# A change to a kernel

A Trainium2 kernel in raw Bass. Each change is traced through the code before it is run; then its result is given, and at the end why.

## The inputs

From the reference program:

~~~python
kernel_name = 'mk_xattn_seq_d4_seqx_r4_0c6d8c'
~~~

The reference program's inputs, by name, type and shape:

~~~text
x: float32 [2, 1024, 256]
ctx_1024: float32 [2, 77, 256]
mask_1xS2_bf0: bool [1, 77]
L0_xattn_norm1_scale: float32 [256]
L0_xattn_norm2_scale: float32 [256]
L0_xattn_Wq: float32 [256, 256]
L0_xattn_bq: float32 [256]
L0_xattn_Wk: float32 [256, 256]
L0_xattn_bk: float32 [256]
L0_xattn_Wv: float32 [256, 256]
L0_xattn_bv: float32 [256]
L0_xattn_Wz: float32 [256, 256]
L0_xattn_bz: float32 [256]
L0_xattn_Wgz: float32 [256, 256]
L0_xattn_bgz: float32 [256]
L0_xattn_Wgh: float32 [256, 256]
L0_xattn_bgh: float32 [256]
L0_xattn_Wg1: float32 [256, 64]
L0_xattn_bg1: float32 [64]
L0_xattn_Wg2: float32 [64, 256]
L0_xattn_bg2: float32 [256]
L0_xattn_Wgc1: float32 [256, 64]
L0_xattn_bgc1: float32 [64]
L0_xattn_Wgc2: float32 [64, 256]
L0_xattn_bgc2: float32 [256]
L0_xattn_Awq: float32 [256, 256]
L0_xattn_abq: float32 [256]
L0_xattn_Awk: float32 [256, 256]
L0_xattn_abk: float32 [256]
L0_xattn_Awv: float32 [256, 256]
L0_xattn_abv: float32 [256]
L0_xattn_Awo: float32 [256, 256]
L0_xattn_abo: float32 [256]
L0_xattn_Wf1: float32 [256, 1024]
L0_xattn_bf1: float32 [1024]
L0_xattn_Wf2: float32 [1024, 256]
L0_xattn_bf2: float32 [256]
L1_xattn_norm1_w: float32 [256]
L1_xattn_norm1_b: float32 [256]
L1_xattn_norm2_w: float32 [256]
L1_xattn_norm2_b: float32 [256]
L1_xattn_norm3_w: float32 [256]
L1_xattn_norm3_b: float32 [256]
L1_xattn_gamma1: float32 [256]
L1_xattn_gamma2: float32 [256]
L1_xattn_fc1_w: float32 [4, 256]
L1_xattn_fc1_b: float32 [4]
L1_xattn_fc2_w: float32 [256, 4]
L1_xattn_fc2_b: float32 [256]
L2_xattn_Wq: float32 [256, 256]
L2_xattn_bq: float32 [256]
L2_xattn_Wk: float32 [256, 256]
L2_xattn_bk: float32 [256]
L2_xattn_Wv: float32 [256, 256]
L2_xattn_bv: float32 [256]
L2_xattn_Wo: float32 [256, 256]
L2_xattn_ln_gamma: float32 [256]
L2_xattn_ln_beta: float32 [256]
L3_xattn_m_norm_w: float32 [256]
L3_xattn_in_proj_w: float32 [256, 1288]
L3_xattn_conv_w: float32 [768, 4]
L3_xattn_conv_b: float32 [768]
L3_xattn_dt_bias: float32 [8]
L3_xattn_A_log: float32 [8]
L3_xattn_D_skip: float32 [8]
L3_xattn_gnorm_w: float32 [512]
L3_xattn_out_proj_w: float32 [512, 256]
L3_xattn_ca_ln_w: float32 [256]
L3_xattn_ca_ln_b: float32 [256]
L3_xattn_Wq: float32 [256, 256]
L3_xattn_Wk: float32 [256, 256]
L3_xattn_Wv: float32 [256, 256]
L3_xattn_Wo: float32 [256, 256]
~~~

## The kernel

This version passes the check below. Parts that the changes do not touch are left out, as marked.

~~~python
from contextlib import ExitStack
import numpy as np
import concourse.bass as bass
from concourse import mybir
F32 = mybir.dt.float32
BF16 = mybir.dt.bfloat16
I32 = mybir.dt.int32
U8 = mybir.dt.uint8
ALU = mybir.AluOpType
ACT = mybir.ActivationFunctionType
AX = mybir.AxisListType
P = 128
B, S, D, M = 2, 1024, 256, 77
DC = D // P
T = 512
J = S // T
SUB = T // P
MP = 96
SLOTS = 8
HALF = 4 * M
FF = 1024
DQ = D // 4
DI, DS, HM, PD = 512, 128, 8, 64
XBC = (DI + 2 * DS) // P
TAPS = 4
HEADS0, HEADS2, HEADS3 = 8, 16, 8
SWEEPS_BF, SWEEPS_F = 3, 3
FALLBACK_TEST = ALU.is_lt
TOL = 2.0 ** -19
# ... lines 30 to 54 left out
CONST = {"ident": (0, 128), "mean": (128, 256), "last": (256, 384), "m32": (384, 388), "m16": (388, 396),
         "future": (396, 524), "ones": (524, 652), "eps6": (652, 653), "eps5": (653, 654), "den": (654, 660)}
NCONST = 660
# ... lines 58 to 60 left out
    def put(name, v):
        c[:, CONST[name][0]:CONST[name][1]] = v
# ... lines 63 to 72 left out
    rows = np.zeros((8, HM * P + T), np.float32)
# ... lines 74 to 76 left out
def xattn_stack_kernel(nc, xT, ctxT, mask, vecs, m0, m1, m2, rows6, consts, rowconsts, outT):
    vcol, nvec, mats, sizes = layout()
    with ExitStack() as ctx:
        def sb(name, shape, dt=F32):
            return ctx.enter_context(nc.sbuf_tensor(name, shape, dt))
        sems = {}
        SHARED = (
# ... lines 84 to 99 left out
        before, home = {}, {}
        for group in SHARED:
            n = 0
            for name, comes in group:
                before[name], home[name] = n, "_".join(g[0] for g in group)
                n += comes
        STARTED = {"vector": ("opg", "x1", "utok", "x3", "x4", "y", "xh"), "scalar": ("yy",), "gpsimd": ("u5x", "u6x", "wx")}
        for names in STARTED.values():
            for name in names:
                before[name] = 1
        def begin(eng, engine):
            for name in STARTED[engine]:
                eng.sem_inc(sem(name), 1)
        def sem(name):
            name = home.get(name, name)
            if name not in sems:
                sems[name] = ctx.enter_context(nc.semaphore(name))
            return sems[name]
        def after(name, n):
            return sem(name), n + before.get(name, 0)
        X = sb("X", [P, DC, B, S])
        CX = sb("CX", [P, DC, B * M])
        CN = sb("CN", [P, NCONST])
        RC = sb("RC", [8, HM * P + T])
        VC = sb("VC", [P, nvec])
        WA = sb("WA", [P, sizes[0]])
        WB = sb("WB", [P, sizes[2]])
        R6 = WA[0:6, sizes[1]:sizes[1] + 5 * D].rearrange("p (a n) -> p a n", a=5)
        KB = sb("KB", [P, B, 2, 2 * HALF])
        VB = sb("VB", [P, B, 2, 6, P])
        VS = sb("VS", [M, B, D])
        CB = sb("CB", [P, 32])
        MX = sb("MX", [P, B, 2, SLOTS])
        RS = sb("RS", [P, B, 2, SLOTS])
        ARENA = 26640
        AR = sb("AR", [P, ARENA])
        ps = ctx.enter_context(nc.psum_tensor("ps", [P, 8, 512], F32))
        def cn(name, rows=P):
            return CN[0:rows, CONST[name][0]:CONST[name][1]]
        def v(name, k=0):
            return VC[:, vcol[name][0] + k:vcol[name][0] + k + 1]
        def w(name, chunks):
            which, lo, hi = mats[name]
            return (WA, WA, WB)[which][:, lo:hi].rearrange("p (c n) -> p c n", c=chunks)
        class Carver:
            def __init__(self, at=0):
                self.at = at
            def take(self, *shape, parts=P):
                n = int(np.prod(shape))
                a = AR[0:parts, self.at:self.at + n]
                self.at += n
                assert self.at <= ARENA, self.at
                if len(shape) == 1:
                    return a
                names = "abcdef"[:len(shape)]
                pat = "p (" + " ".join(names) + ") -> p " + " ".join(names)
                return a.rearrange(pat, **{k: s for k, s in zip(names[:-1], shape[:-1])})
        c1 = Carver()
        XN = c1.take(DC, B, S)
        H = c1.take(DC, B, J, T + 1)
        lower = c1.at
        Z = c1.take(DC, B, S)
        ZG = c1.take(DC, B, S)
        OPG = c1.take(DC, B, S)
        sweeps_at = c1.at
        UG = [[c1.take(T) for _ in range(DC)] for _ in range(B)]
        GZ = [[c1.take(T) for _ in range(DC)] for _ in range(B)]
        AA = [[c1.take(T) for _ in range(DC)] for _ in range(B)]
        HB = VB[:, :, :, :, :].rearrange("p a b c d -> p (a b c d)")[:, 0:DC * B * J * (T + 2) // 2].bitcast(BF16).rearrange(
            "p (c b j s) -> p c b j s", c=DC, b=B, j=J)
        WGB = KB[:, :, :, :].rearrange("p a b c -> p (a b c)")[:, 0:DC * D // 2].bitcast(BF16).rearrange(
            "p (c n) -> p c n", c=DC)
        OKC = sb("OKC", [P, 8])
        TOT = sb("TOT", [1, 4])
        FLAG = sb("FLAG", [1, 4], I32)
        UX = sb("UX", [P, 4, DC, B])
        c1b = Carver(sweeps_at)
        SQ = [c1b.take(DC, T) for _ in range(B)]
        RT = [c1b.take(T) for _ in range(B)]
        GG = [c1b.take(T) for _ in range(B)]
        c1c = Carver(DC * B * S)
        GB = [c1c.take(DC, T) for _ in range(B)]
        assert c1c.at <= lower
        c3 = Carver(lower)
        QS = [c3.take(DC, T) for _ in range(B)]
        PT = [c3.take(6, T) for _ in range(B)]
        ST = [c3.take(DC, T) for _ in range(B)]
        PR = [[c3.take(SLOTS, MP) for _ in range(2)] for _ in range(B)]
        XC = [c3.take(DC, T) for _ in range(B)]
        RTB = [c3.take(T) for _ in range(B)]
        FH = [[QS[b][:, k, :] if k < 2 else PT[b][:, k - 2, :] for k in range(8)] for b in range(B)]
        c4 = Carver(c3.at)
        NX = c4.take(DC, B * M)
        NXS = c4.take(DC, B * M)
        NF = c4.take(B, 4)
        FT6 = c4.take(DC, 6)
        ET6 = c4.take(DC, 6)
        UT = c4.take(B, SUB * J, 8)
        MN = c4.take(B, SUB * J)
        c4r = Carver(0)
        F6C = c4r.take(D)
        E6 = c4r.take(D)
        E1 = c4r.take(D)
        C1 = c4r.take(D)
        G6 = c4r.take(64)
        GS = c4r.take(64)
        U5 = c4r.take(B, S)
        UU = c4r.take(B, S)
        YY = c4r.take(B, S)
        assert c4r.at <= lower
        PE1 = [[PT[b][:, k, :] for k in range(4)] for b in range(B)]
        U5S = [PT[b][:, 4, :] for b in range(B)]
        U6S = [PT[b][:, 5, :] for b in range(B)]
        WU = [ST[b][:, 0, :] for b in range(B)]
        RM = [ST[b][:, 1, :] for b in range(B)]
        c7 = Carver(0)
        XBW = XBC * (T + TAPS - 1)
        xb = [c7.take(XBW) for _ in range(B)]
        XB = [a.rearrange("p (c n) -> p c n", c=XBC) for a in xb]
        CV = [c7.take(XBC, T) for _ in range(B)]
        ZS = [c7.take(SUB, DI) for _ in range(B)]
        LAM = [c7.take(T) for _ in range(B)]
        ROWS = [c7.take(T) for _ in range(B)]
        LNG = [c7.take(T) for _ in range(B)]
        RB = [c7.take(HM, P) for _ in range(B)]
        BT = [c7.take(224) for _ in range(B)]
        STATE = [c7.take(DI) for _ in range(B)]
        HIST = [c7.take(XBC, TAPS - 1) for _ in range(B)]
        XN3 = [c7.take(DC, T) for _ in range(B)]
        SSQ = c7.take(B, SUB)
        SSR = c7.take(B, SUB)
        EEN = c7.take(B, HM)
        SQ7 = [CV[b][:, 0:2, :] for b in range(B)]
        RT7 = [CV[b][:, 2, :] for b in range(B)]
        ET = [ZS[b][:, 0, :] for b in range(B)]
        DTV = [ZS[b][:, 1, :] for b in range(B)]
        DM = [xb[b][:, 0:1024].rearrange("p (h n) -> p h n", h=HM) for b in range(B)]
        XTK = [xb[b][:, 1024:1536] for b in range(B)]
        DTX = [xb[b][:, 1536:2048] for b in range(B)]
        WX = [xb[b][:, 2048:2560] for b in range(B)]
        SE = [xb[b][:, 2560:3072] for b in range(B)]
        TOT6 = sb("TOT6", [6, 2])
        MKU = sb("MKU", [P, -(-M // 4)], I32)
        KEEP = sb("KEEP", [P, M])
        NEG = sb("NEG", [P, M])
        class Chain:
            PER = 160
            def __init__(self, eng, name):
                self.eng, self.sem, self.base, self.n, self.j = eng, sem(name), 0, 0, 0
            def link(self, ins):
                self.n += 1
                ins.then_inc(self.sem, 1)
                self.eng.wait_ge(self.sem, self.j * self.PER + (self.base + self.n))
            def enter(self, j):
                self.base += self.n
                self.n, self.j = 0, j
            def turn(self):
                assert self.n < self.PER, self.n
                self.eng.sem_inc(self.sem, self.PER - self.n)
            def leave(self, trips):
                self.base += self.PER * trips
                self.n, self.j = 0, 0
        def mm(out, lhsT, rhs, first=True, last=True):
            return nc.tensor.matmul(out, lhsT, rhs, start=first, stop=last)
        def nk(j, per, k):
            return j * per + (k + 1)
        def n2(j, b):
            return nk(j, B, b)
        def tj(j):
            return bass.ds(j * T, T)
        def feat(w_, c, mo):
            return w_[:, c, mo * P:(mo + 1) * P]
        def bc(a, n, axis):
            a = a.unsqueeze(axis)
            shape = list(a.shape)
            shape[axis] = n
            return a.broadcast_to(shape)
        def bank(b, k):
            return ps[:, 4 * b + k, :]
        BS = range(B)
        vidx = {"CQb": 0, "gcb": 2, "zgb": 3, "xob": 5, "q3b": 7, "A": 9}
        def cb(name, k=0):
            return CB[:, vidx[name] + k:vidx[name] + k + 1]
        CQ = w("WqT", 2)
        CG = w("WkT", 2)
        NORMS = {"r1": 0, "r2": B * J, "cn": 2 * B * J, "l1": 2 * B * J + 1, "x3": 3 * B * J + 1, "r3": 4 * B * J + 1, "l3": 5 * B * J + 1}
        CENTRED = {"cn": 0, "l1": 1, "x3": B * J + 1, "l3": 2 * B * J + 1}
        LAYER = {"a0": 0, "a2": 1, "a3": 2}
        STEPS = {"a0": 0, "a2": 8 * J, "a3": 24 * J}
        CHUNKS = {"a0": 0, "a2": 4 * J, "a3": 8 * J}
        def norm_pe(pe, p, j, src, sq, mean, width=T, bs=BS):
            if mean:
                for b in bs:
                    pe.wait_ge(*after("norm_sum", CENTRED[p] + nk(j, len(bs), b)))
                    mm(bank(b, 0)[:, 0:width], cn("mean"), sq[b][:, 0, 0:width]).then_inc(sem("norm_mean"), 1)
            for b in bs:
                pe.wait_ge(*after("norm_sqs", NORMS[p] + nk(j, len(bs), b)))
                mm(bank(b, 1)[:, 0:width], cn("mean"), sq[b][:, 0, 0:width]).then_inc(sem("norm_ms"), 1)
        def norm_act(act, p, j, src, sq, rt, eps, mean, xc=None, width=T, bs=BS):
            for b in bs:
                if mean:
                    act.wait_ge(*after("norm_xc", CENTRED[p] + nk(j, len(bs), b)))
                nc.scalar.activation(sq[b][:, :, 0:width], xc[b][:, :, 0:width] if mean else src(b), ACT.Square).then_inc(sem("norm_sq"), 1)
            for b in bs:
                act.wait_ge(*after("norm_ms", NORMS[p] + nk(j, len(bs), b)))
                nc.scalar.activation(rt[b][:, 0:width], bank(b, 1)[:, 0:width], ACT.Sqrt, bias=cn(eps)).then_inc(sem("norm_rt"), 1)
        def norm_dve(dve, ch, p, j, src, sq, rt, out, mean, xc=None, width=T, bs=BS):
            if mean:
                for b in bs:
                    nc.vector.tensor_tensor(sq[b][:, 0, 0:width], src(b)[:, 0], src(b)[:, 1], ALU.add).then_inc(sem("norm_sum"), 1)
                for b in bs:
                    dve.wait_ge(*after("norm_mean", CENTRED[p] + nk(j, len(bs), b)))
                    nc.vector.tensor_tensor(xc[b][:, :, 0:width], src(b), bc(bank(b, 0)[:, 0:width], DC, 1), ALU.subtract).then_inc(sem("norm_xc"), 1)
            for b in bs:
                dve.wait_ge(*after("norm_sq", NORMS[p] + nk(j, len(bs), b)))
                nc.vector.tensor_tensor(sq[b][:, 0, 0:width], sq[b][:, 0, 0:width], sq[b][:, 1, 0:width], ALU.add).then_inc(sem("norm_sqs"), 1)
            for b in bs:
                dve.wait_ge(*after("norm_rt", NORMS[p] + nk(j, len(bs), b)))
                ch.link(nc.vector.reciprocal(rt[b][:, 0:width], rt[b][:, 0:width]))
                nc.vector.tensor_tensor(out(b), xc[b][:, :, 0:width] if mean else src(b), bc(rt[b][:, 0:width], DC, 1), ALU.mult).then_inc(sem("norm_xn"), 1)
        def prep_pe(pe, p, wk, wv):
            for g in range(2):
                for c in range(DC):
                    last = mm(ps[:, g, 0:B * M], feat(wk, c, g), CX[:, c, :], c == 0, c == DC - 1)
                last.then_inc(sem("kv_kp"), 1)
            for b in BS:
                for c in range(DC):
                    last = mm(ps[0:M, 2, b * D:(b + 1) * D], CX[:, c, b * M:(b + 1) * M], wv[:, c, :], c == 0, c == DC - 1)
            last.then_inc(sem("kv_vp"), 1)
        def prep_act(act, p):
            act.wait_ge(*after("kv_vp", LAYER[p] + 1))
            nc.scalar.activation(VS[:, :, :].rearrange("m b n -> m (b n)"), ps[0:M, 2, :], ACT.Copy).then_inc(sem("kv_vs"), 1)
        def prep_dve(dve, ch, p, bias, hg, masked=False):
            for g in range(2):
                dve.wait_ge(*after("kv_kp", 2 * LAYER[p] + g + 1))
                for b in BS:
                    out = KB[:, b, g, 0:hg * M].rearrange("p (h m) -> p h m", h=hg)
                    ins = nc.vector.scalar_tensor_tensor(out=out, in0=bc(ps[:, g, b * M:(b + 1) * M], hg, 1), scalar=v(bias, g) if bias else 0.0,
                                                         in1=bc(cn("m32" if hg == 4 else "m16"), M, 2), op0=ALU.add, op1=ALU.mult)
                    if masked:
                        ch.link(ins)
                        ins = nc.vector.tensor_tensor(out, out, bc(KEEP[:, :], hg, 1), ALU.mult)
                    ins.then_inc(sem("kv_kb"), 1)
        def prep_sp(sp, p, hg):
            sp.wait_ge(*after("kv_vz", LAYER[p] + 1))
            sp.wait_ge(*after("kv_vs", LAYER[p] + 1))
            width, n = P // hg, 0
            for h in range(hg):
                m = 0
                while m < M:
                    chunk, part = divmod(MP * h + m, P)
                    k = min(M - m, P - part)
                    for b in BS:
                        sp.dma_start(VB[part:part + k, b, :, chunk, h * width:(h + 1) * width],
                                     VS[m:m + k, b, :].rearrange("m (g n) -> m g n", g=2)[:, :, h * width:(h + 1) * width]
                                     ).then_inc(sem("kv_vb"), 16)
                        n += 1
                    m += k
            return n
        def pieces(hg):
            return B * sum(1 + ((MP * h) // P != (MP * h + M - 1) // P) for h in range(hg))
        def steps(units):
            return [(u, s, b) for u in range(units) for s in range(SUB) for b in BS]
# ... lines 363 to 389 left out
                        last = nc.tensor.transpose(bank(b, 2 + k // 4)[:, (k % 4) * P:(k % 4 + 1) * P], flat[:, k * P:(k + 1) * P], cn("ident"))
# ... lines 391 to 400 left out
        def ctx_at(units, k, b):
            return 2 * b + k if units == 1 else 2 * k + b
# ... lines 403 to 425 left out
        def attn_dve(dve, ch, p, j, units, masked=False):
# ... lines 427 to 456 left out
        def attn_pool(pool, p, j, units):
            seq = steps(units)
            per = len(seq)
            for n, (u, s, b) in enumerate(seq):
                k = (n // 2) % 2
                pr = PR[b][k][:, :, 0:M]
                pool.wait_ge(*after("att_ri", STEPS[p] + nk(j, per, n)))
                nc.gpsimd.tensor_tensor(pr, pr, bc(RS[:, b, k, :], M, 2), ALU.mult).then_inc(sem("att_pn"), 1)
        def lin_pe(pe, sig, j, wname_or_ap, rhs, order, ready=None):
            for b in BS:
                if ready is not None:
                    ready(b)
                for mo in range(DC):
                    for c in range(DC):
                        last = mm(bank(b, order[mo]), feat(wname_or_ap, c, mo), rhs(b, c), c == 0, c == DC - 1)
                    last.then_inc(sem(sig), 1)
        block = ctx.enter_context(nc.Block())
        def xs(b, j):
            return X[:, :, b, tj(j)]
        def cx_src(b):
            return CX[:, :, :]
        @block.sync
        def _(sp):
            sp.dma_start(VC[:, :], vecs).then_inc(sem("ld_vec"), 16)
            sp.dma_start(CN[:, :], consts).then_inc(sem("ld_cn"), 16)
            sp.dma_start(CX[:, :, :].rearrange("p c n -> p (c n)"), ctxT).then_inc(sem("ld_cx"), 16)
            a, z_ = mats["WqT"][1], mats["Awo"][2]
            sp.dma_start(WA[:, a:z_], m0[:, a:z_]).then_inc(sem("ld_w0"), 16)
            sp.dma_start(WA[:, 0:a], m0[:, 0:a]).then_inc(sem("ld_kv0"), 16)
            sp.dma_start(WA[:, z_:sizes[0]], m0[:, z_:sizes[0]]).then_inc(sem("ld_ffn"), 16)
            sp.dma_start(RC[:, :], rowconsts).then_inc(sem("ld_rc"), 16)
            sp.dma_start(WB[:, :], m2).then_inc(sem("ld_w12"), 16)
            sp.dma_start(MKU[:, :], mask.broadcast_to([P, -(-M // 4)])).then_inc(sem("ld_mask"), 16)
            prep_sp(sp, "a0", 4)
            sp.wait_ge(*after("x1", B * J))
            sp.dma_start(WA[0:6, sizes[1]:sizes[1] + 5 * D], rows6).then_inc(sem("ld_r6"), 16)
            sp.dma_start(WA[:, 0:sizes[1]], m1).then_inc(sem("ld_w3"), 16)
            prep_sp(sp, "a2", 8)
            prep_sp(sp, "a3", 4)
            with sp.Fori(0, J) as j:
                for b in BS:
                    sp.wait_ge(*after("y", n2(j, b)))
                    sp.dma_start(outT[:, :, b, tj(j)], X[:, :, b, tj(j)]).then_inc(sem("st"), 16)
            sp.wait_ge(*after("st", 16 * B * J))
        @block.gpsimd
        def _(pool):
            begin(pool, "gpsimd")
            nc.gpsimd.dma_start(X[:, :, :, :].rearrange("p c b s -> p (c b s)"), xT).then_inc(sem("ld_x"), 16)
            def products(j):
                for q in range(2 * B):
                    jj, b = q // B, q % B
                    for mo in range(DC):
                        pool.wait_ge(*after("g", nk(j, 8, 2 * q + mo)))
                        nc.gpsimd.tensor_tensor(GZ[b][mo], UG[b][mo], Z[:, mo, b, jj * T:(jj + 1) * T], ALU.mult).then_inc(sem("gz"), 1)
# ... lines 511 to 513 left out
            pool.wait_ge(*after("decided", 1))
            nc.gpsimd.memset(VB[:, :, :, :, :].rearrange("p a b c d -> p (a b c d)"), 0.0).then_inc(sem("kv_vz"), 1)
            for b in BS:
                for k in range(2):
                    nc.gpsimd.memset(PR[b][k].rearrange("p h m -> p (h m)"), 0.0).then_inc(sem("pr0"), 1)
            with pool.Fori(0, J) as j:
                attn_pool(pool, "a0", j, 1)
            pool.wait_ge(*after("x1", B * J))
            nc.gpsimd.memset(VB[:, :, :, :, :].rearrange("p a b c d -> p (a b c d)"), 0.0).then_inc(sem("kv_vz"), 1)
            for t in (UU, YY):
                nc.gpsimd.memset(t[0:33].rearrange("p b s -> p (b s)"), 0.0).then_inc(sem("uy0"), 1)
            for t in (G6, GS):
                nc.gpsimd.memset(t[0:6], 0.0).then_inc(sem("g60"), 1)
            pool.wait_ge(*after("uy0", 2))
            pool.wait_ge(*after("g60", 2))
            nc.gpsimd.memset(YY[32:33].rearrange("p b s -> p (b s)"), 1.0).then_inc(sem("y1s"), 1)
            for b in BS:
                nc.gpsimd.memset(U5S[b][0:6], 1.0).then_inc(sem("us1"), 1)
                nc.gpsimd.memset(U6S[b][0:6], 1.0).then_inc(sem("us1"), 1)
            pool.wait_ge(*after("y1s", 1))
            pool.wait_ge(*after("us1", 4))
            with pool.Fori(0, J) as j:
                for b in BS:
                    pool.wait_ge(*after("f", nk(j, 4, 2 * b + 1)))
                    pool.wait_ge(*after("ld_x", 16))
                    nc.gpsimd.tensor_copy(X[:, :, b, tj(j)], QS[b]).then_inc(sem("fx"), 1)
                for b in BS:
                    pool.wait_ge(*after("b1_ri", n2(j, b)))
                    pr = PR[b][0][:, 0:4, 0:M]
                    nc.gpsimd.tensor_tensor(pr, pr, bc(RS[:, b, 0, 0:4], M, 2), ALU.mult).then_inc(sem("b1_pn"), 1)
                for b in BS:
                    pool.wait_ge(*after("h4", n2(j, b)))
                    pool.wait_ge(*after("ld_x", 16))
                    nc.gpsimd.tensor_copy(U5[0:6, b, tj(j)], U5S[b][0:6]).then_inc(sem("u5x"), 1)
                for b in BS:
                    pool.wait_ge(*after("u6", n2(j, b)))
                    pool.wait_ge(*after("ld_x", 16))
                    nc.gpsimd.tensor_copy(UU[0:6, b, tj(j)], U6S[b][0:6]).then_inc(sem("u6x"), 1)
            pool.wait_ge(*after("x2", 4 * B))
            with pool.Fori(0, J) as j:
                attn_pool(pool, "a2", j, 2)
            pool.wait_ge(*after("x3", 4 * J))
            for b in BS:
                nc.gpsimd.memset(HIST[b].rearrange("p c n -> p (c n)"), 0.0).then_inc(sem("m0"), 1)
                nc.gpsimd.memset(STATE[b], 0.0).then_inc(sem("m0"), 1)
                nc.gpsimd.memset(ROWS[b][0:96], 0.0).then_inc(sem("m0"), 1)
                nc.gpsimd.memset(LNG[b][0:40], 0.0).then_inc(sem("m0"), 1)
                nc.gpsimd.memset(RB[b][0:40].rearrange("p h n -> p (h n)"), 0.0).then_inc(sem("m0"), 1)
            nc.gpsimd.memset(VB[:, :, :, :, :].rearrange("p a b c d -> p (a b c d)"), 0.0).then_inc(sem("kv_vz"), 1)
            pool.wait_ge(*after("m0", 10))
# ... lines 564 to 583 left out
                        nc.gpsimd.tensor_tensor(WX[b].rearrange("p (h n) -> p h n", h=HM), x3, bc(BT[b][:, P + 64:P + 72], PD, 2), ALU.mult).then_inc(sem("wx"), 1)
# ... lines 585 to 591 left out
        def _(pe):
# ... lines 593 to 636 left out
            def sweep(j, hin, wgt):
                for q in range(2 * B):
                    jj, b = q // B, q % B
                    pe.wait_ge(*after("h", nk(j, 8, 2 * q + 1)))
                    for mo in range(DC):
                        for c in range(DC):
                            last = mm(bank(b, 2 * jj + mo), wgt[:, c, mo * P:(mo + 1) * P], hin[:, c, b, jj, 0:T], c == 0, c == DC - 1)
                        last.then_inc(sem("hm"), 1)
# ... lines 645 to 704 left out
                last = nc.tensor.transpose(ps[:, 2, 8 * c:8 * c + 6], F6C[0:6, c * P:(c + 1) * P], cn("ident", 6)[:, 0:6])
# ... lines 706 to 708 left out
                last = nc.tensor.transpose(ps[:, 3, 8 * c:8 * c + 6], E6[0:6, c * P:(c + 1) * P], cn("ident", 6)[:, 0:6])
# ... lines 710 to 723 left out
            pe.wait_ge(*after("nf", 1))
            with pe.Fori(0, J) as j:
                pe.wait_ge(*after("utok", j * 8))
                pe.wait_ge(*after("yy", j * B))
                norm_pe(pe, "l1", j, None, ST, True)
                for b in BS:
                    pe.wait_ge(*after("f", nk(j, 4, 2 * b + 1)))
# ... lines 731 to 737 left out
                        last = nc.tensor.transpose(bank(b, 3)[0:M, s * P:(s + 1) * P], PR[b][0][:, s, 0:M], cn("ident"))
# ... lines 739 to 746 left out
                for b in BS:
                    pe.wait_ge(*after("wu", n2(j, b)))
                    pe.wait_ge(*after("ld_cn", 16))
                    mm(bank(b, 2)[0:64, :], cn("ones", 6)[:, 0:64], WU[b][0:6, :]).then_inc(sem("var_mm"), 1)
                for b in BS:
                    pe.wait_ge(*after("u6", n2(j, b)))
                    pe.wait_ge(*after("ld_cn", 16))
                    mm(bank(b, 3)[0:64, :], GS[0:6, :], U6S[b][0:6, :]).then_inc(sem("y_mm"), 1)
                    for s in range(SUB):
                        last = nc.tensor.transpose(bank(b, 0)[:, 8 * s:8 * s + 6], U6S[b][0:6, s * P:(s + 1) * P], cn("ident", 6)[:, 0:6])
                    last.then_inc(sem("ut_mm"), 1)
            pe.wait_ge(*after("u6x", B * J))
            pe.wait_ge(*after("yy", B * J))
            pe.wait_ge(*after("utok", 8 * J))
            for t in range(SUB * J):
                for b in BS:
                    if t >= 2:
                        pe.wait_ge(*after("mn", 2 * (t - 2) + b + 1))
                    for half in range(2):
                        last = mm(bank(b, 2 * (t % 2) + half), UU[0:6, b, t * P:(t + 1) * P], YY[0:6, b, half * T:(half + 1) * T])
                    last.then_inc(sem("p1"), 1)
            for b in BS:
                pe.wait_ge(*after("mn", 2 * (SUB * J - 1) + b + 1))
                for t in range(SUB * J):
                    last = nc.tensor.transpose(bank(b, t // 4)[0:1, (t % 4) * P:(t % 4 + 1) * P], MN[:, b, t:t + 1], cn("ident"))
                last.then_inc(sem("mr_mm"), 1)
            for half in range(2):
                for k in range(SUB * J + 1):
                    for b in BS:
                        n = (half * 8 + k) * 2 + b
                        if k < 8:
                            if k == 0 and half == 0:
                                pe.wait_ge(*after("mrow", b + 1))
                                pe.wait_ge(*after("y1s", 1))
                            if n >= 4:
                                pe.wait_ge(*after("p2e", n - 4 + 1))
                            mm(bank(b, k % 2), YY[0:33, b, k * P:(k + 1) * P], UU[0:33, b, half * T:(half + 1) * T]).then_inc(sem("p2"), 1)
                        if k >= 1:
                            pe.wait_ge(*after("p2e", n - 2 + 1))
                            if k == 1 and half == 1:
# ... lines 787 to 790 left out
                for b in BS:
                    pe.wait_ge(*after("o6", 2 * half + b + 1))
                    mm(bank(b, 3)[0:6, :], cn("den", 6), RM[b][0:6, :]).then_inc(sem("den_mm"), 1)
                for b in BS:
                    pe.wait_ge(*after("oo", 2 * half + b + 1))
# ... lines 796 to 828 left out
            with pe.Fori(0, J) as j:
# ... lines 830 to 858 left out
                for s in range(SUB):
                    for b in BS:
                        k = 2 * s + b
                        sub = slice(s * P, (s + 1) * P)
                        if s == 0:
                            pe.wait_ge(*after("xs", n2(j, b)))
                            pe.wait_ge(*after("rows", n2(j, b)))
                            pe.wait_ge(*after("zs", nk(j, 8, 6 + b)))
                        else:
                            pe.wait_ge(*after("y7", nk(j, 8, k - 2)))
                            pe.wait_ge(*after("s7", nk(j, 8, k - 2)))
                        for c in range(4):
                            last = nc.tensor.transpose(bank(b, 0)[:, c * P:(c + 1) * P], CV[b][:, c, sub], cn("ident"))
                        last.then_inc(sem("xtk_mm"), 1)
                        nc.tensor.transpose(bank(b, 1)[:, 0:P], CV[b][:, 4, sub], cn("ident"))
                        nc.tensor.transpose(bank(b, 1)[:, P:P + 96], ROWS[b][0:96, sub], cn("ident", 96)[:, 0:96])
# ... lines 875 to 880 left out
                        mm(bank(b, 1)[:, 384:392], cn("last"), BT[b][:, P + 32:P + 40]).then_inc(sem("een_mm"), 1)
# ... lines 882 to 905 left out
                            last = nc.tensor.transpose(bank(b, s % 2)[:, c * P:(c + 1) * P], ZS[b][:, s, :][:, c * P:(c + 1) * P], cn("ident"))
# ... lines 907 to 926 left out
                        last.then_inc(sem("y_mm3"), 1)
        @block.scalar
        def _(act):
            begin(act, "scalar")
            act.wait_ge(*after("ld_cn", 16))
            act.wait_ge(*after("ld_vec", 16))
            act.wait_ge(*after("ld_x", 16))
            with act.Fori(0, J) as j:
                act.wait_ge(*after("opg", j * B))
                norm_act(act, "r1", j, lambda b: xs(b, j), SQ, RT, "eps6", False)
                for b in BS:
                    for mo in range(DC):
                        act.wait_ge(*after("z_mm", nk(j, 4, 2 * b + mo)))
                        nc.scalar.activation(Z[:, mo, b, tj(j)], bank(b, 2 + mo), ACT.Identity, bias=v("bz", mo)).then_inc(sem("z"), 1)
                act.wait_ge(*after("wready", 1))
                for b in BS:
# ... lines 943 to 949 left out
            def gates(j):
                for q in range(2 * B):
                    for mo in range(DC):
                        act.wait_ge(*after("u", nk(j, 8, 2 * q + mo)))
                        nc.scalar.activation(UG[q % B][mo], UG[q % B][mo], ACT.Sigmoid).then_inc(sem("g"), 1)
# ... lines 955 to 1000 left out
            with act.Fori(0, J) as j:
# ... lines 1002 to 1011 left out
                for b in BS:
                    act.wait_ge(*after("h4_mm", n2(j, b)))
                    if j is not None:
                        act.wait_ge(*after("u5x", j * B))
                    nc.scalar.activation(U5S[b][0:4, :], bank(b, 0)[0:4, :], ACT.Gelu, bias=v("fc1b")[0:4]).then_inc(sem("h4"), 1)
                for b in BS:
                    act.wait_ge(*after("var_mm", n2(j, b)))
                    nc.scalar.activation(RM[b][0:6, :], bank(b, 2)[0:6, :], ACT.Sqrt, bias=cn("eps5", 6)).then_inc(sem("rm"), 1)
                act.wait_ge(*after("uy0", 2))
                for b in BS:
                    act.wait_ge(*after("y_mm", n2(j, b)))
                    nc.scalar.activation(YY[0:6, b, tj(j)], bank(b, 3)[0:6, :], ACT.Copy).then_inc(sem("yy"), 1)
            for b in BS:
                act.wait_ge(*after("mr_mm", b + 1))
                act.wait_ge(*after("uy0", 2))
                nc.scalar.activation(UU[32:33, b, :], ps[0:1, 4 * b:4 * b + 2, :].rearrange("p k n -> p (k n)"), ACT.Copy).then_inc(sem("mrow"), 1)
            for half in range(2):
                for k in range(SUB * J):
                    for b in BS:
                        n = (half * 8 + k) * 2 + b
                        act.wait_ge(*after("p2", n + 1))
                        nc.scalar.activation(PE1[b][k % 4], bank(b, k % 2), ACT.Exp).then_inc(sem("p2e"), 1)
            prep_act(act, "a2")
            with act.Fori(0, J) as j:
                act.wait_ge(*after("x3", j * 4))
                for b in BS:
                    for mo in range(DC):
# ... lines 1039 to 1044 left out
            with act.Fori(0, J) as j:
# ... lines 1046 to 1064 left out
                for b in BS:
                    act.wait_ge(*after("lam", n2(j, b)))
                    act.wait_ge(*after("m0", 10))
                    nc.scalar.activation(ROWS[b][32:40], LAM[b][0:8], ACT.Exp).then_inc(sem("el"), 1)
                    act.wait_ge(*after("led", n2(j, b)))
                    nc.scalar.activation(ROWS[b][64:72], ROWS[b][64:72], ACT.Exp).then_inc(sem("ew"), 1)
                for s in range(SUB):
                    for b in BS:
                        k = 2 * s + b
                        act.wait_ge(*after("z3_mm", nk(j, 8, k)))
                        act.wait_ge(*after("rows", n2(j, b)))
                        nc.scalar.activation(ZS[b][:, s, :], bank(b, (3, 0)[s % 2]), ACT.Silu).then_inc(sem("zs"), 1)
                for b in BS:
                    act.wait_ge(*after("cv", nk(j, 12, XBC * b + 5)))
# ... lines 1079 to 1111 left out
        def _(dve):
# ... lines 1113 to 1118 left out
            TT, TS, STT = nc.vector.tensor_tensor, nc.vector.tensor_scalar, nc.vector.scalar_tensor_tensor
# ... lines 1120 to 1144 left out
                    TS(OPG[:, :, b, tj(j)], GB[b], 1.0, None, ALU.add).then_inc(sem("opg"), 1)
# ... lines 1146 to 1204 left out
                        nc.vector.tensor_copy(H[:, :, :, jj, 0:1], H[:, :, :, jj - 1, T:T + 1]).then_inc(sem("xh"), 1)
# ... lines 1206 to 1215 left out
                        TT(H[:, :, :, jj, bass.ds(t + 1, 1)].rearrange("p c b s -> p c (b s)"), UX[:, 3], UX[:, 1], ALU.add).then_inc(sem("xh"), 1)
# ... lines 1217 to 1243 left out
                    ins.then_inc(sem("x1"), 1)
# ... lines 1245 to 1264 left out
            dve.sem_inc(sem("e1"), 1)
            with dve.Fori(0, J) as j:
                ch.enter(j)
                norm_dve(dve, ch, "l1", j, lambda b: xs(b, j), ST, RTB, lambda b: XC[b], True, XC)
                for b in BS:
                    dve.wait_ge(*after("norm_xn", NORMS["l1"] + n2(j, b)))
                    for c in range(DC):
# ... lines 1272 to 1281 left out
                for b in BS:
                    dve.wait_ge(*after("h4", n2(j, b)))
                    dve.wait_ge(*after("wu_mm", n2(j, b)))
                    TT(WU[b][0:6, :], bank(b, 1)[0:6, :], U5S[b][0:6, :], ALU.mult).then_inc(sem("wu"), 1)
                for b in BS:
                    dve.wait_ge(*after("rm", n2(j, b)))
                    dve.wait_ge(*after("us1", 4))
                    dve.wait_ge(*after("u6x", j * B))
                    ch.link(nc.vector.reciprocal(RM[b][0:6, :], RM[b][0:6, :]))
                    TT(U6S[b][0:5, :], U5S[b][0:5, :], RM[b][0:5, :], ALU.mult).then_inc(sem("u6"), 1)
                for b in BS:
                    dve.wait_ge(*after("ut_mm", n2(j, b)))
                    for s in range(SUB):
                        nc.vector.tensor_copy(UT[:, b, bass.ds(j * SUB + s, 1), 0:6].rearrange("p a n -> p (a n)"), bank(b, 0)[:, 8 * s:8 * s + 6]).then_inc(sem("utok"), 1)
                ch.turn()
            ch.leave(J)
            for t in range(SUB * J):
                for b in BS:
                    k = 2 * (t % 2)
                    dve.wait_ge(*after("p1", 2 * t + b + 1))
                    nc.vector.tensor_reduce(MN[:, b, t:t + 1], ps[:, 4 * b + k:4 * b + k + 2, :].rearrange("p k n -> p (k n)"), AX.X, ALU.max, negate=True).then_inc(sem("mn"), 1)
            dve.wait_ge(*after("fx", B * J))
            for half in range(2):
                for b in BS:
                    dve.wait_ge(*after("o6_mm", 2 * half + b + 1))
                    nc.vector.tensor_copy(RM[b][0:6, :], bank(b, 2)[0:6, :]).then_inc(sem("o6"), 1)
                for b in BS:
                    dve.wait_ge(*after("den_mm", 2 * half + b + 1))
                    ch.link(nc.vector.reciprocal(WU[b][0:6, :], bank(b, 3)[0:6, :]))
                    TT(WU[b][0:6, :], WU[b][0:6, :], RM[b][0:6, :], ALU.mult).then_inc(sem("oo"), 1)
                for b in BS:
                    for mo in range(DC):
# ... lines 1314 to 1351 left out
            ET_A = cb("A")[0:8]
# ... lines 1353 to 1357 left out
            with dve.Fori(0, J) as j:
# ... lines 1359 to 1379 left out
                for b in BS:
# ... lines 1381 to 1385 left out
                    lam = LAM[b][0:8].rearrange("p (s n) -> p s n", s=SUB)
                    TT(ROWS[b][64:72].rearrange("p (s n) -> p s n", s=SUB), lam[:, :, P - 1:P].broadcast_to([8, SUB, P]), lam, ALU.subtract).then_inc(sem("led"), 1)
                for b in BS:
                    dve.wait_ge(*after("ew", n2(j, b)))
                    ch.link(nc.vector.tensor_copy(ET[b][64:72], ROWS[b][0:8]))
                    TT(ROWS[b][64:72], ROWS[b][64:72], ET[b][64:72], ALU.mult).then_inc(sem("rows"), 1)
                for s in range(SUB):
                    for b in BS:
                        k = 2 * s + b
                        dve.wait_ge(*after("dmm", nk(j, 8, k)))
                        dve.wait_ge(*after("hist", n2(j, b)))
                        dve.wait_ge(*after("cv", nk(j, 12, 11)))
                        TT(DM[b], ps[:, 4 * b + 2:4 * b + 4, :].rearrange("p k (h n) -> p (k h) n", h=4), bc(cn("future"), HM, 1), ALU.add).then_inc(sem("dms"), 1)
                        dve.wait_ge(*after("xtk", nk(j, 8, k)))
                        dve.wait_ge(*after("bt", nk(j, 8, k)))
# ... lines 1401 to 1428 left out
                    ins.then_inc(sem("x4"), 1)
# ... lines 1430 to 1445 left out
def pack_cols(a, n):
    out = np.zeros((n * P,), np.float32)
    a = np.asarray(a).reshape(-1)
    out[:a.size] = a
    return out.reshape(n, P).T
def kernel(**inputs):
# ... lines 1452 to 1457 left out
    def chunks(a):
        k, n = a.shape
        return a.reshape(k // P, P, n).transpose(1, 0, 2).reshape(P, -1)
    vecs = np.zeros((P, nvec), f)
    def put(name, a, n):
        vecs[:, vcol[name][0]:vcol[name][1]] = pack_cols(a, n)
# ... lines 1464 to 1481 left out
    def putm(name, a):
        which, lo, hi = mats[name]
        packs[which][:, lo:hi] = a
# ... lines 1485 to 1508 left out
    args = [nc.dram_tensor(f"in_{k}", a.shape, mybir.dt.from_np(a.dtype), kind="ExternalInput").ap() for k, a in arrays.items()]
    out = nc.dram_tensor("out", (P, DC, B, S), F32, kind="ExternalOutput").ap()
# ... lines 1511 to 1515 left out
~~~

## The check

Each version is built for the chip and then run in the instruction-level simulator with its race detector on. The run must end, and the outputs must be finite and agree with the reference within bounds. A version can fail by a data race, a semaphore race, a deadlock, NaN or inf, wrong values, a read of memory that it has not written, or a refusal by the build. The simulator fills memory that was never written with NaN and refuses most reads of bytes that still belong to an earlier tile.

## Change 1, to the kernel above

~~~diff
--- before.py
+++ after.py
@@ -103,7 +103,7 @@
             for name, comes in group:
                 before[name], home[name] = n, "_".join(g[0] for g in group)
                 n += comes
-        STARTED = {"vector": ("opg", "x1", "utok", "x3", "x4", "y", "xh"), "scalar": ("yy",), "gpsimd": ("u5x", "u6x", "wx")}
+        STARTED = {"vector": ("opg", "x1", "utok", "x3", "x4", "y", "xh", "u_low", "y_low"), "gpsimd": ("u5x", "wx")}
         for names in STARTED.values():
             for name in names:
                 before[name] = 1
@@ -195,7 +195,9 @@
         FT6 = c4.take(DC, 6)
         ET6 = c4.take(DC, 6)
         UT = c4.take(B, SUB * J, 8)
-        MN = c4.take(B, SUB * J)
+        MN = c4.take(B, SUB * J, 4)
+        MB = c4.take(B * SUB * J * 2).bitcast(BF16).rearrange("p (b t k) -> p b t k", b=B, t=SUB * J)
+        MR = c4.take(B, SUB * J)
         c4r = Carver(0)
         F6C = c4r.take(D)
         E6 = c4r.take(D)
@@ -204,14 +206,21 @@
         G6 = c4r.take(64)
         GS = c4r.take(64)
         U5 = c4r.take(B, S)
-        UU = c4r.take(B, S)
-        YY = c4r.take(B, S)
+        UP = c4r.take(3 * B * S // 2).bitcast(BF16).rearrange("p (k b s) -> p k b s", k=3, b=B)
+        ROWS1 = 9 * 6
+        flat = VB[:, :, :, :, :].rearrange("p a b c d -> p (a b c d)")
+        YP = flat[:, 0:3 * B * S // 2].bitcast(BF16).rearrange("p (k b s) -> p k b s", k=3, b=B)
+        flat = KB[:, :, :, :].rearrange("p a b c -> p (a b c)")
+        US = flat[:, 0:B * S // 2].bitcast(BF16).rearrange("p (b s) -> p b s", b=B)
+        YS = flat[:, B * S // 2:B * S].bitcast(BF16).rearrange("p (b s) -> p b s", b=B)
+        MP3 = c4r.take(B * S // 2).bitcast(BF16).rearrange("p (b s) -> p b s", b=B)
         assert c4r.at <= lower
         PE1 = [[PT[b][:, k, :] for k in range(4)] for b in range(B)]
         U5S = [PT[b][:, 4, :] for b in range(B)]
         U6S = [PT[b][:, 5, :] for b in range(B)]
         WU = [ST[b][:, 0, :] for b in range(B)]
         RM = [ST[b][:, 1, :] for b in range(B)]
+        UR, YR = WU, RM
         c7 = Carver(0)
         XBW = XBC * (T + TAPS - 1)
         xb = [c7.take(XBW) for _ in range(B)]
@@ -491,6 +500,14 @@
             sp.wait_ge(*after("x1", B * J))
             sp.dma_start(WA[0:6, sizes[1]:sizes[1] + 5 * D], rows6).then_inc(sem("ld_r6"), 16)
             sp.dma_start(WA[:, 0:sizes[1]], m1).then_inc(sem("ld_w3"), 16)
+            sp.wait_ge(*after("y1s", 1))
+            sp.wait_ge(*after("u_low", B * J))
+            sp.wait_ge(*after("y_low", B * J))
+            for k in range(9):
+                sp.dma_start(US[6 * k:6 * k + 6], UP[0:6, k // 3]).then_inc(sem("pairs"), 16)
+                sp.dma_start(YS[6 * k:6 * k + 6], YP[0:6, k % 3]).then_inc(sem("pairs"), 16)
+            sp.wait_ge(*after("mrow", B))
+            sp.dma_start(US[ROWS1:ROWS1 + 3], MP3[0:3]).then_inc(sem("pairs"), 16)
             prep_sp(sp, "a2", 8)
             prep_sp(sp, "a3", 4)
             with sp.Fori(0, J) as j:
@@ -519,14 +536,10 @@
             with pool.Fori(0, J) as j:
                 attn_pool(pool, "a0", j, 1)
             pool.wait_ge(*after("x1", B * J))
-            nc.gpsimd.memset(VB[:, :, :, :, :].rearrange("p a b c d -> p (a b c d)"), 0.0).then_inc(sem("kv_vz"), 1)
-            for t in (UU, YY):
-                nc.gpsimd.memset(t[0:33].rearrange("p b s -> p (b s)"), 0.0).then_inc(sem("uy0"), 1)
+            nc.gpsimd.memset(YS[0:ROWS1 + 3].rearrange("p b s -> p (b s)"), 1.0).then_inc(sem("y1s"), 1)
             for t in (G6, GS):
                 nc.gpsimd.memset(t[0:6], 0.0).then_inc(sem("g60"), 1)
-            pool.wait_ge(*after("uy0", 2))
             pool.wait_ge(*after("g60", 2))
-            nc.gpsimd.memset(YY[32:33].rearrange("p b s -> p (b s)"), 1.0).then_inc(sem("y1s"), 1)
             for b in BS:
                 nc.gpsimd.memset(U5S[b][0:6], 1.0).then_inc(sem("us1"), 1)
                 nc.gpsimd.memset(U6S[b][0:6], 1.0).then_inc(sem("us1"), 1)
@@ -545,10 +558,8 @@
                     pool.wait_ge(*after("h4", n2(j, b)))
                     pool.wait_ge(*after("ld_x", 16))
                     nc.gpsimd.tensor_copy(U5[0:6, b, tj(j)], U5S[b][0:6]).then_inc(sem("u5x"), 1)
-                for b in BS:
-                    pool.wait_ge(*after("u6", n2(j, b)))
-                    pool.wait_ge(*after("ld_x", 16))
-                    nc.gpsimd.tensor_copy(UU[0:6, b, tj(j)], U6S[b][0:6]).then_inc(sem("u6x"), 1)
+            pool.wait_ge(*after("pairs", 16 * 19))
+            nc.gpsimd.memset(VB[:, :, :, :, :].rearrange("p a b c d -> p (a b c d)"), 0.0).then_inc(sem("kv_vz"), 1)
             pool.wait_ge(*after("x2", 4 * B))
             with pool.Fori(0, J) as j:
                 attn_pool(pool, "a2", j, 2)
@@ -724,7 +735,7 @@
             pe.wait_ge(*after("nf", 1))
             with pe.Fori(0, J) as j:
                 pe.wait_ge(*after("utok", j * 8))
-                pe.wait_ge(*after("yy", j * B))
+                pe.wait_ge(*after("y_low", j * B))
                 norm_pe(pe, "l1", j, None, ST, True)
                 for b in BS:
                     pe.wait_ge(*after("f", nk(j, 4, 2 * b + 1)))
@@ -755,20 +766,19 @@
                     for s in range(SUB):
                         last = nc.tensor.transpose(bank(b, 0)[:, 8 * s:8 * s + 6], U6S[b][0:6, s * P:(s + 1) * P], cn("ident", 6)[:, 0:6])
                     last.then_inc(sem("ut_mm"), 1)
-            pe.wait_ge(*after("u6x", B * J))
-            pe.wait_ge(*after("yy", B * J))
+            pe.wait_ge(*after("pairs", 16 * 18))
             pe.wait_ge(*after("utok", 8 * J))
             for t in range(SUB * J):
                 for b in BS:
                     if t >= 2:
                         pe.wait_ge(*after("mn", 2 * (t - 2) + b + 1))
                     for half in range(2):
-                        last = mm(bank(b, 2 * (t % 2) + half), UU[0:6, b, t * P:(t + 1) * P], YY[0:6, b, half * T:(half + 1) * T])
+                        last = mm(bank(b, 2 * (t % 2) + half), US[0:ROWS1, b, t * P:(t + 1) * P], YS[0:ROWS1, b, half * T:(half + 1) * T])
                     last.then_inc(sem("p1"), 1)
             for b in BS:
-                pe.wait_ge(*after("mn", 2 * (SUB * J - 1) + b + 1))
+                pe.wait_ge(*after("m_parts", b + 1))
                 for t in range(SUB * J):
-                    last = nc.tensor.transpose(bank(b, t // 4)[0:1, (t % 4) * P:(t % 4 + 1) * P], MN[:, b, t:t + 1], cn("ident"))
+                    last = nc.tensor.transpose(bank(b, t // 4)[0:3, (t % 4) * P:(t % 4 + 1) * P], MN[:, b, t, 1:4], cn("ident"))
                 last.then_inc(sem("mr_mm"), 1)
             for half in range(2):
                 for k in range(SUB * J + 1):
@@ -776,11 +786,10 @@
                         n = (half * 8 + k) * 2 + b
                         if k < 8:
                             if k == 0 and half == 0:
-                                pe.wait_ge(*after("mrow", b + 1))
-                                pe.wait_ge(*after("y1s", 1))
+                                pe.wait_ge(*after("pairs", 16 * 19))
                             if n >= 4:
                                 pe.wait_ge(*after("p2e", n - 4 + 1))
-                            mm(bank(b, k % 2), YY[0:33, b, k * P:(k + 1) * P], UU[0:33, b, half * T:(half + 1) * T]).then_inc(sem("p2"), 1)
+                            mm(bank(b, k % 2), YS[0:ROWS1 + 3, b, k * P:(k + 1) * P], US[0:ROWS1 + 3, b, half * T:(half + 1) * T]).then_inc(sem("p2"), 1)
                         if k >= 1:
                             pe.wait_ge(*after("p2e", n - 2 + 1))
                             if k == 1 and half == 1:
@@ -862,7 +871,7 @@
                         sub = slice(s * P, (s + 1) * P)
                         if s == 0:
                             pe.wait_ge(*after("xs", n2(j, b)))
-                            pe.wait_ge(*after("rows", n2(j, b)))
+                            pe.wait_ge(*after("rows7", n2(j, b)))
                             pe.wait_ge(*after("zs", nk(j, 8, 6 + b)))
                         else:
                             pe.wait_ge(*after("y7", nk(j, 8, k - 2)))
@@ -927,7 +936,6 @@
                         last.then_inc(sem("y_mm3"), 1)
         @block.scalar
         def _(act):
-            begin(act, "scalar")
             act.wait_ge(*after("ld_cn", 16))
             act.wait_ge(*after("ld_vec", 16))
             act.wait_ge(*after("ld_x", 16))
@@ -1017,14 +1025,19 @@
                 for b in BS:
                     act.wait_ge(*after("var_mm", n2(j, b)))
                     nc.scalar.activation(RM[b][0:6, :], bank(b, 2)[0:6, :], ACT.Sqrt, bias=cn("eps5", 6)).then_inc(sem("rm"), 1)
-                act.wait_ge(*after("uy0", 2))
-                for b in BS:
+                for b in BS:
+                    act.wait_ge(*after("u6", n2(j, b)))
+                    nc.scalar.activation(UP[0:6, 0, b, tj(j)], U6S[b][0:6], ACT.Copy).then_inc(sem("u_parts"), 1)
                     act.wait_ge(*after("y_mm", n2(j, b)))
-                    nc.scalar.activation(YY[0:6, b, tj(j)], bank(b, 3)[0:6, :], ACT.Copy).then_inc(sem("yy"), 1)
+                    nc.scalar.activation(YP[0:6, 0, b, tj(j)], bank(b, 3)[0:6, :], ACT.Copy).then_inc(sem("y_parts"), 1)
+                for b in BS:
+                    act.wait_ge(*after("ur", n2(j, b)))
+                    nc.scalar.activation(UP[0:6, 1, b, tj(j)], UR[b][0:6, :], ACT.Copy).then_inc(sem("u_parts"), 1)
+                    act.wait_ge(*after("yr", n2(j, b)))
+                    nc.scalar.activation(YP[0:6, 1, b, tj(j)], YR[b][0:6, :], ACT.Copy).then_inc(sem("y_parts"), 1)
             for b in BS:
                 act.wait_ge(*after("mr_mm", b + 1))
-                act.wait_ge(*after("uy0", 2))
-                nc.scalar.activation(UU[32:33, b, :], ps[0:1, 4 * b:4 * b + 2, :].rearrange("p k n -> p (k n)"), ACT.Copy).then_inc(sem("mrow"), 1)
+                nc.scalar.activation(MP3[0:3, b, :], ps[0:3, 4 * b:4 * b + 2, :].rearrange("p k n -> p (k n)"), ACT.Copy).then_inc(sem("mrow"), 1)
             for half in range(2):
                 for k in range(SUB * J):
                     for b in BS:
@@ -1072,7 +1085,7 @@
                     for b in BS:
                         k = 2 * s + b
                         act.wait_ge(*after("z3_mm", nk(j, 8, k)))
-                        act.wait_ge(*after("rows", n2(j, b)))
+                        act.wait_ge(*after("rows7", n2(j, b)))
                         nc.scalar.activation(ZS[b][:, s, :], bank(b, (3, 0)[s % 2]), ACT.Silu).then_inc(sem("zs"), 1)
                 for b in BS:
                     act.wait_ge(*after("cv", nk(j, 12, XBC * b + 5)))
@@ -1265,6 +1278,7 @@
             dve.sem_inc(sem("e1"), 1)
             with dve.Fori(0, J) as j:
                 ch.enter(j)
+                dve.wait_ge(*after("utok", j * 8))
                 norm_dve(dve, ch, "l1", j, lambda b: xs(b, j), ST, RTB, lambda b: XC[b], True, XC)
                 for b in BS:
                     dve.wait_ge(*after("norm_xn", NORMS["l1"] + n2(j, b)))
@@ -1286,9 +1300,19 @@
                 for b in BS:
                     dve.wait_ge(*after("rm", n2(j, b)))
                     dve.wait_ge(*after("us1", 4))
-                    dve.wait_ge(*after("u6x", j * B))
+                    dve.wait_ge(*after("u_low", j * B))
                     ch.link(nc.vector.reciprocal(RM[b][0:6, :], RM[b][0:6, :]))
                     TT(U6S[b][0:5, :], U5S[b][0:5, :], RM[b][0:5, :], ALU.mult).then_inc(sem("u6"), 1)
+                for b in BS:
+                    dve.wait_ge(*after("u_parts", nk(j, 2 * B, b)))
+                    TT(UR[b][0:6, :], U6S[b][0:6], UP[0:6, 0, b, tj(j)], ALU.subtract).then_inc(sem("ur"), 1)
+                    dve.wait_ge(*after("y_parts", nk(j, 2 * B, b)))
+                    TT(YR[b][0:6, :], bank(b, 3)[0:6, :], YP[0:6, 0, b, tj(j)], ALU.subtract).then_inc(sem("yr"), 1)
+                for b in BS:
+                    dve.wait_ge(*after("u_parts", nk(j, 2 * B, B + b)))
+                    TT(UP[0:6, 2, b, tj(j)], UR[b][0:6, :], UP[0:6, 1, b, tj(j)], ALU.subtract).then_inc(sem("u_low"), 1)
+                    dve.wait_ge(*after("y_parts", nk(j, 2 * B, B + b)))
+                    TT(YP[0:6, 2, b, tj(j)], YR[b][0:6, :], YP[0:6, 1, b, tj(j)], ALU.subtract).then_inc(sem("y_low"), 1)
                 for b in BS:
                     dve.wait_ge(*after("ut_mm", n2(j, b)))
                     for s in range(SUB):
@@ -1299,7 +1323,15 @@
                 for b in BS:
                     k = 2 * (t % 2)
                     dve.wait_ge(*after("p1", 2 * t + b + 1))
-                    nc.vector.tensor_reduce(MN[:, b, t:t + 1], ps[:, 4 * b + k:4 * b + k + 2, :].rearrange("p k n -> p (k n)"), AX.X, ALU.max, negate=True).then_inc(sem("mn"), 1)
+                    nc.vector.tensor_reduce(MN[:, b, t, 0:1], ps[:, 4 * b + k:4 * b + k + 2, :].rearrange("p k n -> p (k n)"), AX.X, ALU.max, negate=True).then_inc(sem("mn"), 1)
+            for b in BS:
+                dve.wait_ge(*after("mn", 2 * (SUB * J - 1) + b + 1))
+                ch.link(nc.vector.tensor_copy(MB[:, b, :, 0], MN[:, b, :, 0]))
+                ch.link(nc.vector.tensor_copy(MN[:, b, :, 1], MB[:, b, :, 0]))
+                ch.link(TT(MR[:, b, :], MN[:, b, :, 0], MN[:, b, :, 1], ALU.subtract))
+                ch.link(nc.vector.tensor_copy(MB[:, b, :, 1], MR[:, b, :]))
+                ch.link(nc.vector.tensor_copy(MN[:, b, :, 2], MB[:, b, :, 1]))
+                TT(MN[:, b, :, 3], MR[:, b, :], MN[:, b, :, 2], ALU.subtract).then_inc(sem("m_parts"), 1)
             dve.wait_ge(*after("fx", B * J))
             for half in range(2):
                 for b in BS:
@@ -1388,7 +1420,7 @@
                 for b in BS:
                     dve.wait_ge(*after("ew", n2(j, b)))
                     ch.link(nc.vector.tensor_copy(ET[b][64:72], ROWS[b][0:8]))
-                    TT(ROWS[b][64:72], ROWS[b][64:72], ET[b][64:72], ALU.mult).then_inc(sem("rows"), 1)
+                    TT(ROWS[b][64:72], ROWS[b][64:72], ET[b][64:72], ALU.mult).then_inc(sem("rows7"), 1)
                 for s in range(SUB):
                     for b in BS:
                         k = 2 * s + b
~~~

### Trace

1. Hunks in order.
- STARTED drops `yy` and `u6x`, adds `u_low` and `y_low` on vector.
- `MN` gains a last dim of 4; `MB` and `MR` are new in c4.
- c4r swaps `UU`, `YY` for `UP` and `MP3`. `YP` lies over VB, `US` and `YS` over KB; `UR, YR = WU, RM`.
- SP gets 18 DMAs and then a 19th, all on `pairs`.
- Pool: the VB memset moves after `pairs`, `YS` is set to 1.0, and the UU and YY work goes.
- PE: `y_low` and `pairs` waits, K=54 and K=57 bf16 matmuls, a [P,3] transpose.
- ACT: `begin` removed; UP, YP and MP3 copies.
- DVE: residuals, the split of MN, and a `utok` wait at the loop top.
- `rows` becomes `rows7` on DVE, PE and ACT.

2. Space. c4r: 4·256 + 128 = 1152, U5 to 3200, UP (3·2·1024/2 = 3072) to 6272, MP3 to 7296; `lower` = 4096 + 2·2·2·513 = 8200. It fits. c3 ends at 8200 + 2048 + 6144 + 2048 + 3072 + 2048 + 1024 = 24584. c4 reaches 25360 after UT, then 64 + 32 + 16 gives 25472, below 26640. MB: 32 floats are 64 bf16, and with b=2, t=8 the pattern yields k=4; indices 0 and 1 exist. VB holds 2·2·6·128 = 3072 words, exactly YP. KB holds 2464 words; US and YS use 2048.

3. Does something else still own KB or VB? Layer a0 reads them on PE. Pool sets YS after `x1`, SP writes US after `x1`, and ACT writes YP after `y_mm`, which PE issues after its a0 work. The next KB writer is `prep_dve` for a2, behind `kv_kp`. Can that `prep_pe` precede p2? It leaves `ps[0:M, 2, :]` for `prep_act(act, "a2")`, which ACT reaches only after all 32 `p2e`. The l1 loop and p1 write bank(0,2), the same bank, so `prep_pe` has to follow them. PE matmuls complete in program order by the Trainium skill's tensor engine page, so `kv_kp` covers the p2 reads of US and YS.

4. The `u` split, trip j=0. DVE finishes `u6` for both b. ACT does u0, y0, u1, y1: `u_parts` 1, 2 and `y_parts` 1, 2. DVE waits nk(0,4,0)=1 and writes UR[0]; UR is WU, last read by PE's `var_mm`, covered by `rm` for both b. YR is RM; DVE's own earlier read is covered because `u_parts` follows `u6`. ACT's second phase makes 3 and 4; DVE waits nk(0,4,2)=3 and nk(0,4,3)=4. At j=1 the counts are 5 to 8, four increments per trip. They match.

5. Can ACT and DVE meet in a PSUM bank? DVE reads bank(0,3) after `y_parts` 1, while ACT may be in bank(1,3), which is index 7. For b=1 the wait is 2. PE's rewrite of bank 3 at j=1 waits `y_low` at 1 + 2 = 3, which is both DVE subtractions of trip 0. The new reader is inside that count. The PSUM page's bank × quadrant collision is avoided.

6. Reuse in the next trip. `norm_dve` writes ST[b][:,0], which is UR. ACT's read was finished before `u_low`; DVE's read of UR precedes the new `utok` wait, 1 + 8 = 9 at j=1. ACT's Square overwrites YR after `norm_xc`. U6S is rewritten after `u_low`, hence after ACT's copy, and its PE readers were covered by `ut_mm` before. UP and YP use disjoint columns per trip.

7. Is each byte written before it is read? U6S row 5 comes from Pool's memset (`us1`); its residual is 0. `y_mm` fills 64 rows and six are read. UP planes 0 and 1 come from ACT, plane 2 from DVE; SP waits `u_low` and `y_low` at 1+4, one increment per b per trip plus the start. US rows 6k to 6k+5 reach 53, YS likewise; YS rows 54 to 56 keep 1.0. `y1s` orders the memset before the DMAs.

8. Can `pairs` be met by the wrong DMA? PE waits 288 = 16·18. The 19th DMA is issued only after `mrow` 2, which needs p1, which needs that 288. Every other wait is 304, the full total. The shared-semaphore hazard on the DMA page does not arise.

9. Is there a cycle? SP issues ld_r6 and ld_w3 before its new waits. Pool's loop no longer waits on `u6`; after it comes 304, which needs p1, `mn`, `m_parts`, `mr_mm`, `mrow`. None needs `kv_vz` at 2. SP then meets `kv_vz`, whose memset follows 304. ACT reaches MP3 without Pool beyond the loop. It closes.

10. Split of MN. For b=0 the wait is `mn` 15, t=7; for b=1 it is 16. Each copy is linked, so the same-engine read-after-write warning on the vector page is met; the last TT signals `m_parts`. PE transposes into banks (b,0) and (b,1), whose last reader was the reduce at t=6. Output is ps[0:3], copied to MP3 by ACT. Bank(b,0) is rewritten by p2 after 304, thus after `mrow`. Ten extra links sit outside the PER-bounded body, where `base + n` carries them on.

11. Values. Three bf16 parts cover an fp32 mantissa closely; k//3 and k%3 form all nine products. p2 adds the three parts of the negated max times 1.0. K=54 or 57 starts at partition 0, both operands are bf16, N=512 fills one bank. Narrow writes go only to SBUF; fp32 goes to PSUM. Pool touches no PSUM, and DMA partition offsets such as 6 or 54 cross no compute-engine rule.

12. Moved VB memset: YP's DMA sources are finished at 304, and YP's ACT and DVE accesses lie before `y_low`. VB pieces for a2 come after `kv_vz`. All shown names with `yy`, `u6x` or `uy0` waits are gone together. STARTED overrides `before`, so `yy` and `u6x` carried no shared offset.

13. `rows7`: the increment and both printed waits agree, 2 per trip. SHARED is left out; a group counting increments of `rows` or `uy0` would strand its later members. The net semaphore growth is five, with the total unseen. Neither can be decided from printed lines.

14. Weighing: no printed line shows a fault. The riskiest new access is DVE's second read of bank(b,3), closed by `pe.wait_ge(*after("y_low", j * B))`. The residual risk is in the unseen SHARED table. The forecast is a pass.

Verdict before the run: it passes the check (chance of passing: 77 in 100).

### Result

The version failed with a data race.

~~~text
RaceCondition: Single-core race (core 0)
READ(AR) without proper synchronization with prior op WRITE(AR) which is Pool instruction #116, but this READ is only synchronized with Pool instructions through #115.
Prior Instruction I-319 :  PL TensorCopy out=[dt.float32@AR_set:R[Pool_tmp_324][[26640, 6], [1, 512]]] in=[dt.float32@AR_set+12296:[[26640, 6], [1, 512]]]  update:S[u5x]++1
Current Instruction I-1596 :  PE Matmult out=[dt.float32@ps_set+1536:[[4096, 128], [1, 512]]] in=[dt.float32@AR_set+1664:[[26640, 6], [1, 512]], dt.float32@AR_set+768:[[26640, 6], [1, 128]]] start_tensor_calc=False stop_tensor_calc=True tile_size=(32, 128) tile_position=(0, 0)  update:S[zg_mm_f1_mm_h4_mm_p1_x2_mm_xtk_mm]++1
~~~

## Trying a fix

The message sets a PE matmult (I-1596) reading AR+1664 against Pool's #116, a TensorCopy signalling `u5x`. U5 starts at 4·256 + 128 = 1152, so 1664 is U5, b=0, second half. The copy's source, AR+12296, is 8200 + 2048 + 4·512: U5S[0]. It writes `U5[0:6, b, tj(j)]` in trip j=1. #115 is the preceding `b1_pn` product. ACT's `after("u5x", j * B)` covers only the j=0 copies. The change removed PE's `pe.wait_ge(*after("u6x", B * J))`; those Pool copies followed both U5 copies, so that wait had ordered them too. Its replacement, `pairs`, depends on `u_low` and `y_low`, never on `u5x`. PE needs all B·J U5 copies before the later matmuls; the old wait's place is printed and precedes them all, b=1 included.

~~~diff
--- before.py
+++ after.py
@@ -767,4 +767,5 @@
                         last = nc.tensor.transpose(bank(b, 0)[:, 8 * s:8 * s + 6], U6S[b][0:6, s * P:(s + 1) * P], cn("ident", 6)[:, 0:6])
                     last.then_inc(sem("ut_mm"), 1)
+            pe.wait_ge(*after("u5x", B * J))
             pe.wait_ge(*after("pairs", 16 * 18))
             pe.wait_ge(*after("utok", 8 * J))
~~~

The wait asks for 1 + 4 = 5: Pool's starting increment and four U5 copies, so #116 and the b=1 copy after it are both covered. Pool needs only `h4` for the last copy, which ACT gives inside its loop, so no cycle forms. No space or semaphore is added. The reported read comes after the p1 and p2 code, so much of the change has already run; the left-out a2 and a3 code and the final values remain the risk. Chance of passing: 88 in 100.

The patched version passed the check.

The run confirms that `u5x` at 5 closes the race, and the check finds no further fault; the patched version was not run on a chip. The patch cures the fault and keeps the change. It orders more than the read needs: p1 and p2, which read no U5, also wait for the copies. "never on `u5x`" is false: in trip 1 `u_low` and `y_low` rest on `h4`, behind ACT's wait at 3. What `pairs` lacks is the last two copies. "Pool needs only `h4`" leaves out the earlier waits of Pool's loop on `f` and `b1_ri`; the message has PE synchronised through #115, which stands behind them, so the conclusion that no cycle forms holds.

## Why change 1 failed

A reader on another engine must wait for the count that the write of the bytes it reads brings, or for something ordered behind that write; for the second half of U5 that write is in the last trip. In the passing kernel the `u6x` copies stood behind the U5 copies in Pool's program, so PE's wait on `u6x` protected the reads as well. The rule comes from the message. The Trainium skill's architecture page also calls unsynchronised access a real hazard, so a chip could read stale U5. That was not run.

The trace in hindsight. The false step is 14, in its forecast of a pass and in where it puts the risk: DVE's second read of bank(b,3) is ordered, and the fault was not in the SHARED table. Its "no printed line shows a fault" proves little, since PE's reads of U5 are left out. The forecast rests on an omission at step 12: "All shown names with `yy`, `u6x` or `uy0` waits are gone together". That shows that no wait was stranded, but nothing there asks what else a removed wait had ordered. Step 9 noted that Pool's loop "no longer waits on `u6`" but looked for a cycle, not for lost order. Step 7 went over U6S, UP, YP, US and YS and did not visit U5, which the change does not edit.

The printed code would have raised the question, though the lines in which PE reads U5 are left out. Following `u5x` to its final value, 5, would have shown that the one printed wait on it asks for at most 3, and that `pairs` brings in no later U5 copy.

The recounted sums of steps 2, 4, 8 and 10 hold. Step 13's net of five is right as a count of names, nine new and four gone; whether each gone name had a semaphore of its own depends on the SHARED table, which is left out.

To carry over. When a change deletes a wait, with or without its producer, list the earlier instructions that the wait also covered, on the producer's engine and on those that engine had waited for. For each buffer they write or read, down to the last trip, find another order that still reaches the access which depends on it.
